# A change to a kernel

A Trainium2 kernel in Tile for eight cores. Each change is traced through the code before it is run; then its result is given, and at the end why.

## The inputs

From the reference program:

~~~python
kernel_name = 'mk_vit_tower_d1_tok_img256_2c0ea5'
~~~

The reference program's inputs, by name, type and shape, before any split over the cores:

~~~text
x: bfloat16 [4, 64, 512, 64]
L0_tok_W: bfloat16 [256, 1152]
L0_attn_W_qkv: bfloat16 [256, 768]
L0_attn_b_qkv: bfloat16 [768]
L0_attn_W_out: bfloat16 [256, 256]
L0_attn_b_out: bfloat16 [256]
L0_ffn_router_w: bfloat16 [8, 256]
L0_ffn_w1: bfloat16 [8, 256, 256]
L0_ffn_b1: bfloat16 [8, 256]
L0_ffn_w2: bfloat16 [8, 256, 256]
L0_ffn_b2: bfloat16 [8, 256]
~~~

## The kernel

This version passes the check below. Lines that stand in the diff are not repeated here, as marked.

~~~python
from contextlib import ExitStack
import ml_dtypes
import numpy as np
import concourse.bass as bass
import concourse.tile as tile
from concourse import mybir
from concourse.libnrt import PhysicalAddress, logical_to_physical_core_id
from concourse.replica_groups import get_dma_mask_from_physical
BF = mybir.dt.bfloat16
F32 = mybir.dt.float32
ACT = mybir.ActivationFunctionType
ALU = mybir.AluOpType
AX = mybir.AxisListType
PS = bass.MemoryType.PSUM
GROUPS = [list(range(8))]
ROWS = [
    (("R", 0), ("R", 8)), (("R", 2), ("R", 6)), (("R", 4), ("I", 4)), (("I", 2), ("I", 6)),
    (("R", 1), ("R", 7)), (("R", 3), ("R", 5)), (("I", 1), ("I", 7)), (("I", 3), ("I", 5)),
]
def _bf16(v):
    u = np.asarray(v, np.float32).view(np.uint32)
    r = (u + 0x7FFF + ((u >> 16) & 1)) & np.uint32(0xFFFF0000)
    return r.view(np.float32)
def _coef(kind, f, p):
    a = 2.0 * np.pi * ((f * p) % 16) / 16.0
    c = np.cos(a) if kind == "R" else -np.sin(a)
    return 0.0 if abs(c) < 1e-9 else c
def _dft_tables():
    scales = []
    for j in range(8):
        vals = sorted({abs(_coef(k, f, j)) for pr in ROWS for (k, f) in pr} - {0.0})
        s = np.linspace(1.0, 2.0, 20001)
        err = np.zeros_like(s)
        for v in vals:
            err = np.maximum(err, np.abs(_bf16((s * v).astype(np.float32)) / (s * v) - 1))
        scales.append(float(s[int(np.argmin(err))]))
    tab = np.zeros((8, 8, 2), np.float32)
    for j in range(8):
        for kt, pr in enumerate(ROWS):
            for h, (kind, f) in enumerate(pr):
                tab[j, kt, h] = _bf16(np.float32(scales[j] * _coef(kind, f, j)))
    return tab, scales
def _peer(arm, rank):
    node = arm.node_id_4
    logical = arm.logical - arm.logical % 8 + rank
    phys = logical_to_physical_core_id(logical, node, trn_type="TRN2")
    pa = PhysicalAddress.from_phys(phys, node_id=node)
    return pa, get_dma_mask_from_physical(arm.pa.phys, phys)
def _route(arm, src, dst):
    base, node = arm.logical - arm.logical % 8, arm.node_id_4
    a, b = (logical_to_physical_core_id(base + r, node, trn_type="TRN2") for r in (src, dst))
    return get_dma_mask_from_physical(a, b)
def input_shard_spec():
    return {"x": (("core_a", "core_b"), None, None, "hbm")}
def kernel(tc, ins, outs):
    nc = tc.nc
    x = ins["x"]
    out = outs[0]
    V, A, T, G, S = nc.vector, nc.scalar, nc.tensor, nc.gpsimd, nc.sync
    pid = nc.sync.partition_id()
    tab, scales = _dft_tables()
    cst = np.zeros((128, 128 + 64 + 64 + 4), np.float32)
    cst[:, 0:128] = np.eye(128)
    cst[:, 128:192] = np.concatenate([np.eye(64), np.eye(64)], 0)
    for j in range(8):
        for kt in range(8):
            col = 192 + (j // 2) * 16 + kt * 2 + j % 2
            sign = -1.0 if kt >= 4 and j % 2 else 1.0
            cst[0:64, col] = sign * tab[j, kt, 0]
            cst[64:128, col] = sign * tab[j, kt, 1]
    for p in range(36):
        cst[p, 256 + p % 4] = 1.0
    cst_d = nc.inline_tensor(cst.astype(ml_dtypes.bfloat16), name="dftconst")
    with ExitStack() as st:
        const = st.enter_context(tc.tile_pool(name="const", bufs=1))
        big = st.enter_context(tc.tile_pool(name="big", bufs=1))
        small = st.enter_context(tc.tile_pool(name="small", bufs=6))
        dram = st.enter_context(tc.tile_pool(name="dram", bufs=2, space=bass.MemoryType.DRAM))
        hA = big.tile([128, 16, 256], F32, name="hA")
        lnT = big.tile([128, 2, 2048], BF, name="lnT")
        q2T = big.tile([128, 2, 2048], BF, name="q2T")
        w1 = big.tile([128, 8, 2, 256], BF, name="w1")
        w2 = big.tile([128, 8, 2, 256], BF, name="w2")
        qp = st.enter_context(tc.tile_pool(name="qp", bufs=2))
        xst = ExitStack()
# ... lines 86 to 92 stand in the diff
        XR = [xp.tile([128, 8, 8, 32], BF, name=f"XR{c}") for c in range(4)]
        XA = xp.tile([128, 8, 32, 32], BF, name="XA")
        XB = xp.tile([128, 8, 32, 32], BF, name="XB")
        xr = x[0].rearrange("c (k q p) v -> q c k p v", k=32, q=2, p=8)
        Wqkv = const.tile([128, 2, 768], BF, name="Wqkv")
        Wo = const.tile([128, 2, 256], BF, name="Wo")
        for ch in range(4):
            ks = slice(8 * ch, 8 * ch + 8)
            S.dma_start(out=XR[ch][0:64], in_=xr[0, :, ks])
            A.dma_start(out=XR[ch][64:128], in_=xr[1, :, ks])
            if ch == 0:
# ... lines 104 to 131 stand in the diff
        scp = const.tile([128, 4], F32, name="scp")
        scm = const.tile([128, 4], F32, name="scm")
        for j in range(8):
            hs = slice(64 * (j % 2), 64 * (j % 2) + 64)
            G.memset(scp[hs, j // 2:j // 2 + 1], 1.0 / (4.0 * scales[j]))
            G.memset(scm[hs, j // 2:j // 2 + 1], -1.0 / (4.0 * scales[j]))
        WX = const.tile([128, 8, 256], BF, name="WX")
        Wqc = const.tile([128, 2, 256], BF, name="Wqc")
        WkA = const.tile([128, 2, 512], BF, name="WkA")
        bkv = const.tile([128, 512], BF, name="bkv")
        smT = const.tile([128, 38], BF, name="smT")
        b1f = const.tile([128, 16], F32, name="b1f")
        bq1 = const.tile([128, 2], F32, name="bq1")
        b2z = const.tile([128, 4, 256], BF, name="b2z")
        mskf = const.tile([128, 4], F32, name="mskf")
        kvr = const.tile([128, 516], F32, name="kvr")
        KVP = const.tile([128, 2, 258], F32, name="KVP")
        KVb = const.tile([128, 2, 256], BF, name="KVb")
        invn = const.tile([128, 16], F32, name="invn")
        def piece_even(ch, i):
            ks = slice(8 * ch, 8 * ch + 8)
            xq = XR[ch][:].rearrange("c k p v -> c p k v")
# ... lines 154 to 199 stand in the diff
                for par in range(2):
                    use = [kt for kt in range(4 * par, 4 * par + 4) if np.any(tab[2 * jp:2 * jp + 2, kt])]
                    for i, kt in enumerate(use):
                        T.matmul(pw[:, par, :], lhsT=M[:, 2 * kt:2 * kt + 2, :].rearrange("p q c -> p (q c)"),
                                 rhs=WT[:, kt, :], start=i == 0, stop=i == len(use) - 1)
                Es = prep.tile([128, 256], F32, name="Es", bufs=2)
# ... lines 206 to 263 stand in the diff
            ts = slice(512 * g, 512 * g + 512)
            q4 = []
            for c in range(2):
                pq = pqs[c]
                for h in range(2):
                    T.matmul(pq[:], lhsT=Wqc[:, h, 128 * c:128 * c + 128], rhs=lnT[:, h, ts],
                             start=h == 0, stop=h == 1)
                A.activation(q2T[:, c, ts], pq[:], ACT.Square, bias=bq1[:, c:c + 1], scale=1024.0)
                q4.append(qp.tile([128, 512], BF, name=f"q4{c}"))
                V.tensor_tensor(q4[c][:], q2T[:, c, ts], q2T[:, c, ts], ALU.mult)
            for tt in range(4):
                for c in range(2):
                    T.matmul(pn[:, tt:tt + 1], lhsT=q4[c][:, 128 * tt:128 * tt + 128],
                             rhs=ones[:, 0:1], start=c == 0, stop=c == 1)
            qs = small.tile([128, 4], F32, name="qs")
            V.tensor_scalar(qs[:], pn[:, 0:4], (1e-19 * 2.0 ** 20) ** 2, None, ALU.max)
            G.tensor_tensor(invn[:, 4 * g:4 * g + 4], qs[:], mhalf[:], ALU.pow)
# ... lines 281 to 287 stand in the diff
                for h in range(2):
                    T.transpose(PT[:, h, :], lnh[t][:, 128 * h:128 * h + 128], ident)
            def p_tok(t):
                j, o = t // 2, t % 2
                Xs = XA if o == 0 else XB
                for p in range(8):
                    T.matmul(PH[t % 3][:, 0:256], lhsT=Xs[:, p, 4 * j:4 * j + 4, :], rhs=WX[:, p, :],
                             start=p == 0, stop=p == 7)
            def p_keys(t):
                pk, ts = PK[t % 2], slice(128 * t, 128 * t + 128)
                T.matmul(pk[:, 0:512], lhsT=E0[:], rhs=bkv[:], start=True, stop=False)
                for h in range(2):
                    T.matmul(pk[:], lhsT=lnT[:, h, ts], rhs=WkA[:, h, :], start=False, stop=h == 1)
            def p_gram(t):
                for c in range(2):
# ... lines 303 to 309 stand in the diff
            def a_square(t):
                k2[t] = work.tile([128, 256], F32, name="k2")
                k2s[t] = small.tile([128, 1], F32, name="k2s")
                A.activation(k2[t][:], PK[t % 2][:, 0:256], ACT.Square, accum_out=k2s[t][:])
            def v_k2p(t):
                rk = small.tile([128, 1], F32, name="rk")
                V.tensor_scalar(k2s[t][:], k2s[t][:], 1e-7, None, ALU.add)
                V.reciprocal(rk[:], k2s[t][:])
                V.tensor_scalar(Zs[t % 4][:].rearrange("p (a f) -> p a f", a=4)[:, 0::3, :],
                                k2[t][:].rearrange("p (c f) -> p c f", c=2), rk[:], None, ALU.mult)
            def v_stats(t):
                st6 = small.tile([128, 6], F32, name="st6")
                V.bn_stats(st6[:], PH[t % 3][:, 0:256])
                mv[t] = small.tile([128, 2], F32, name="mv")
                V.bn_aggr(mv[t][:], st6[:])
            def v_vals(t):
                V.tensor_copy(Zs[t % 4][:, 128:384], PK[t % 2][:, 256:512])
            def v_h(t):
                V.tensor_tensor(hA[:, t, :], PH[t % 3][:, 0:256], boutb[:], ALU.add)
            def g_rstd(t):
                rstd[t] = small.tile([128, 1], F32, name="rstd")
                nmr[t] = small.tile([128, 1], F32, name="nmr")
                G.tensor_scalar(mv[t][:, 1:2], mv[t][:, 1:2], 1e-5, None, ALU.add)
                G.tensor_tensor(rstd[t][:], mv[t][:, 1:2], mhalf[:, 0:1], ALU.pow)
# ... lines 334 to 374 stand in the diff
                if c == 0:
                    A.activation(KVP[:, c, 0:256], psG[c][:, lo:lo + 256], ACT.Copy)
                else:
                    V.tensor_copy(KVP[:, c, 0:256], psG[c][:, lo:lo + 256])
                V.scalar_tensor_tensor(junk[:], psG[c][:, gr:gr + 128], 1.0, identf[:], ALU.mult, ALU.mult,
                                       accum_out=KVP[:, c, 256:257])
            G.memset(KVP[:, :, 257:258], 0.0)
            for arm in tc.SwitchCoreId([mybir.EngineType.Pool], n=256):
                pa, mask = _peer(arm, (arm.logical % 8) ^ 1)
                kcc.remote_dma(kvr[:], KVP[:].rearrange("p c f -> p (c f)"), remote_sem=kcc.sems[0],
                               pid=pa.pnc, routing_id=pa.rid, dma_engine_mask=mask)
                kcc.wait_inc(kcc.sems[0], bin(mask).count("1"), acquire=[kvr[:]])
            kvst.close()
            queries(0, [PH[0], PH[1]], PK[0])
            queries(1, [PH[2], PH[0]], PK[1])
            KVs = work.tile([128, 2, 258], F32, name="KVs", bufs=1)
            rn = small.tile([128, 2], F32, name="rn")
            kv2 = kvr[:].rearrange("p (c f) -> p c f", c=2)
            V.tensor_tensor(rn[:], KVP[:, :, 256], kv2[:, :, 256], ALU.add)
            V.tensor_scalar(rn[:], rn[:], 1e-24, None, ALU.max)
            G.tensor_tensor(rn[:], rn[:], mhalf[:, 0:2], ALU.pow)
            V.tensor_tensor(KVs[:, :, 0:256], KVP[:, :, 0:256], kv2[:, :, 0:256], ALU.add)
            for c in range(2):
                V.tensor_scalar(KVb[:, c, :], KVs[:, c, 0:256], rn[:, c:c + 1], 1.0 / 64.0, ALU.mult, ALU.mult)
# ... lines 399 to 411 stand in the diff
                G.memset(cw[:], 0.0)
# ... lines 413 to 437 stand in the diff
                        A.activation(l2[:], hA[:, 4 * g + tt, :], ACT.Identity, bias=s2[:, tt:tt + 1], scale=rs[:, tt:tt + 1])
                        for h in range(2):
# ... lines 440 to 448 stand in the diff
                    for h in range(2):
                        T.matmul(pL[:, tt, :], lhsT=xT[:, h, 128 * t:128 * t + 128], rhs=rw[:, h, :], start=h == 0, stop=h == 1)
                L = fp.tile([128, 4, 8], F32, name="L")
                V.tensor_copy(L[:], pL)
                sel, mx = [], []
                for i in range(2):
                    m = small.tile([128, 4], F32, name=f"m{i}")
                    V.tensor_reduce(m[:], L[:], AX.X, ALU.max)
                    eq = fp.tile([128, 4, 8], F32, name=f"eq{i}")
                    V.tensor_tensor(eq[:], L[:], m[:].unsqueeze(2).broadcast_to([128, 4, 8]), ALU.is_equal)
                    V.tensor_tensor(eq[:], eq[:], revi[:], ALU.mult)
                    r = small.tile([128, 4], F32, name=f"r{i}")
                    V.tensor_reduce(r[:], eq[:], AX.X, ALU.max)
                    V.tensor_tensor(eq[:], revi[:], r[:].unsqueeze(2).broadcast_to([128, 4, 8]), ALU.is_equal)
                    sel.append(eq)
                    mx.append(m)
                    if i == 0:
                        V.scalar_tensor_tensor(L[:], eq[:], -3.0e38, L[:], ALU.mult, ALU.add)
                gap = small.tile([128, 4], F32, name="gap")
                V.tensor_tensor(gap[:], mx[0][:], mx[1][:], ALU.subtract)
                th = small.tile([128, 4], F32, name="th")
                A.activation(th[:], gap[:], ACT.Tanh, scale=0.5)
                wt = [small.tile([128, 4], F32, name=f"wt{i}") for i in range(2)]
                V.tensor_scalar(wt[0][:], th[:], 0.5, 0.5, ALU.mult, ALU.add)
                V.tensor_scalar(wt[1][:], th[:], -0.5, 0.5, ALU.mult, ALU.add)
                for i in range(2):
                    V.tensor_tensor(sel[i][:], sel[i][:], wt[i][:].unsqueeze(2).broadcast_to([128, 4, 8]), ALU.mult)
                V.tensor_tensor(cw[:, 0:32].rearrange("p (e t) -> p t e", t=4), sel[0][:], sel[1][:], ALU.add)
                G.tensor_copy(cw[:, 32:36], s2[:])
                pc = PU[:, 0, 0, :]
                T.transpose(pc, cw[:], ident)
# ... lines 480 to 499 stand in the diff
                    rank = arm.logical % 8
                    if rank:
                        pa, mask = _peer(arm, 0)
                        occ.remote_dma(stg[:, rank, sl], stg[:, 0, sl], remote_sem=occ.sems[i],
                                       pid=pa.pnc, routing_id=pa.rid, dma_engine_mask=mask)
                    else:
# ... lines 506 to 552 stand in the diff
~~~

## The check

Each version is built for the chip and then run in the instruction-level simulator with its race detector on. The run must end, and the outputs must be finite and agree with the reference within bounds. A version can fail by a data race, a semaphore race, a deadlock, NaN or inf, wrong values, a read of memory that it has not written, or a refusal by the build. The simulator fills memory that was never written with NaN and refuses most reads of bytes that still belong to an earlier tile. Tile gives a tile its slot at its first write; tiles of one tag take their slots in the order in which the code first writes them, while other ready work may be reordered; a deadlock over slots is found when the kernel is built.

## Change 1, to the kernel above

~~~diff
--- before.py
+++ after.py
@@ -86,7 +86,7 @@
         xp = xst.enter_context(tc.tile_pool(name="xp", bufs=1))
         work = xst.enter_context(tc.tile_pool(name="work", bufs=3))
         cb = const.tile([128, 260], BF, name="cb")
-        A.dma_start(out=cb[:], in_=cst_d[:, :])
+        S.dma_start(out=cb[:], in_=cst_d[:, :])
         ident = cb[:, 0:128]
         Wn = const.tile([128, 2, 1152], BF, name="Wn")
         S.dma_start(out=Wn[:], in_=ins["L0_tok_W"][:, :].rearrange("(h p) f -> p h f", p=128))
@@ -104,28 +104,19 @@
                 S.dma_start(out=Wqkv[:], in_=ins["L0_attn_W_qkv"][:, :].rearrange("(h p) f -> p h f", p=128))
         S.dma_start(out=Wo[:], in_=ins["L0_attn_W_out"][:, :].rearrange("(h p) f -> p h f", p=128))
         sm = const.tile([38, 128], BF, name="sm")
-        G.dma_start(out=sm[0:16, :], in_=ins["L0_ffn_b1"][:, :].rearrange("e (h p) -> (e h) p", p=128))
-        G.dma_start(out=sm[16:22, :], in_=ins["L0_attn_b_qkv"][:].rearrange("(a p) -> a p", p=128))
-        G.dma_start(out=sm[22:38, :], in_=ins["L0_ffn_router_w"][:, :].rearrange("e (h p) -> (e h) p", p=128))
         bkrow = const.tile([1, 256], BF, name="bkrow")
-        G.dma_start(out=bkrow[:], in_=ins["L0_attn_b_qkv"][256:512].unsqueeze(0))
         boutb = const.tile([128, 256], BF, name="boutb")
-        G.dma_start(out=boutb[:], in_=ins["L0_attn_b_out"][:].partition_broadcast(128))
         xe = const.tile([64, 32], BF, name="xe")
-        G.dma_start(out=xe[:], in_=x[0, :, 511, :])
         b2r = const.tile([128, 256], BF, name="b2r")
         S.dma_start(out=w1[:], in_=ins["L0_ffn_w1"][:, :, :].rearrange("e (h p) f -> p e h f", p=128))
         S.dma_start(out=w2[:], in_=ins["L0_ffn_w2"][:, :, :].rearrange("e (h p) f -> p e h f", p=128))
         E0 = const.tile([128, 128], BF, name="E0")
-        G.memset(E0[:], 0.0)
-        G.memset(E0[0:1, :], 1.0)
+        V.memset(E0[:], 0.0)
+        V.memset(E0[0:1, :], 1.0)
         mhalf = const.tile([128, 4], F32, name="mhalf")
         G.memset(mhalf[:], -0.5)
         ones = const.tile([128, 128], BF, name="ones")
-        G.memset(ones[:], 1.0)
-        G.memset(b2r[:], 0.0)
-        G.memset(b2r[32:64, :], 1.0)
-        G.dma_start(out=b2r[0:32, :], in_=ins["L0_ffn_b2"][:, :].unsqueeze(1).broadcast_to([8, 4, 256]))
+        V.memset(ones[:], 1.0)
         identf = const.tile([128, 128], F32, name="identf")
         revi = const.tile([128, 4, 8], F32, name="revi")
         Zs = [work.tile([128, 512], BF, name=f"Z{i}", bufs=1) for i in range(4)]
@@ -154,46 +145,53 @@
             d, sl = i % 2, i // 2
             src = d ^ sl
             V.tensor_copy(XA[64 * d:64 * d + 64, sl::2, ks, :], xq[64 * src:64 * src + 64, d::2])
-        def piece_odd_first(ch, i):
+        def piece_odd_first(ch, q):
+            i, hf = q // 2, q % 2
             ks = slice(8 * ch, 8 * ch + 8)
             xq = XR[ch][:].rearrange("c k p v -> c p k v")
-            A.activation(XB[64 * i:64 * i + 64, i::2, ks, :], xq[64:128, i::2], ACT.Copy)
-        def piece_odd_second(ch, i):
+            sl = slice(i + 4 * hf, i + 4 * hf + 3, 2)
+            A.activation(XB[64 * i:64 * i + 64, sl, ks, :], xq[64:128, sl], ACT.Copy)
+        def piece_odd_second(ch, q):
+            i, hf = q // 2, q % 2
             xq = XR[ch][:].rearrange("c k p v -> c p k v")
             d, lo = 1 - i, 1 if ch == 0 else 0
-            G.tensor_copy(XB[64 * d:64 * d + 64, i::2, 8 * ch + lo - 1:8 * ch + 7, :], xq[0:64, d::2, lo:8, :])
+            dst = XB[64 * d:64 * d + 64, i + 4 * hf:i + 4 * hf + 3:2]
+            G.tensor_copy(dst[:, :, 8 * ch + lo - 1:8 * ch + 7, :], xq[0:64, d + 4 * hf:d + 4 * hf + 3:2, lo:8, :])
             if ch == 3:
-                G.tensor_copy(XB[64 * d:64 * d + 64, i::2, 31, :], xe[:].unsqueeze(1).broadcast_to([64, 4, 32]))
+                G.tensor_copy(dst[:, :, 31, :], xe[:].unsqueeze(1).broadcast_to([64, 2, 32]))
         with tc.tile_pool(name="prep", bufs=1) as prep, \
-                tc.tile_pool(name="mj", bufs=4) as mjp, \
                 tc.tile_pool(name="pps", bufs=1, space=PS) as pps:
-            swb = pps.tile([128, 4, 256], BF, name="swb")
-            swf = pps.tile([128, 2, 256], F32, name="swf")
+            warm = pps.tile([128, 512], F32, name="warm")
+            for _ in range(10):
+                T.matmul(warm[:], lhsT=E0[:], rhs=ones[:].unsqueeze(1).broadcast_to([128, 4, 128]), start=True, stop=True)
             WT = prep.tile([128, 8, 256], BF, name="WT")
             gidx = {("R", f): f for f in range(9)}
             gidx.update({("I", f): 9 + f for f in range(9)})
             Wg = Wn[:].rearrange("p h (g c) -> p h g c", c=64)
             Wp = prep.tile([128, 8, 2, 2, 64], BF, name="Wp")
             Ms = []
+            for jp in range(4):
+                M = prep.tile([128, 16, 64], BF, name=f"M{jp}")
+                cf = cb[:, 192 + 16 * jp:192 + 16 * jp + 16]
+                (V if jp < 1 else G).tensor_tensor(
+                    M[:], cf.unsqueeze(2).broadcast_to([128, 16, 64]),
+                    cb[:, 128:192].unsqueeze(1).broadcast_to([128, 16, 64]), ALU.mult)
+                Ms.append(M)
             for kt, (a, b) in enumerate(ROWS):
                 ga, gb = gidx[a], gidx[b]
                 V.tensor_copy(Wp[:, kt], Wg[:, :, ga:gb + 1:gb - ga, :])
-            for jp in range(4):
-                M = mjp.tile([128, 16, 64], BF, name="M")
-                cf = cb[:, 192 + 16 * jp:192 + 16 * jp + 16]
-                (V if jp < 2 else G).tensor_tensor(
-                    M[:], cf.unsqueeze(2).broadcast_to([128, 16, 64]),
-                    cb[:, 128:192].unsqueeze(1).broadcast_to([128, 16, 64]), ALU.mult)
-                Ms.append(M)
-            for kt in range(8):
-                pt = pps.tile([128, 256], BF, name="pt", bufs=2)
-                for h in range(2):
-                    T.transpose(pt[:, 128 * h:128 * h + 128],
-                                Wp[:, kt, h].rearrange("p g c -> p (g c)"), ident)
-                if kt % 2 == 0:
-                    A.activation(WT[:, kt, :], pt[:], ACT.Copy)
+            for k2 in range(4):
+                pt = pps.tile([128, 2, 256], BF, name="pt", bufs=3)
+                for i in range(2):
+                    for h in range(2):
+                        T.transpose(pt[:, i, 128 * h:128 * h + 128],
+                                    Wp[:, 2 * k2 + i, h].rearrange("p g c -> p (g c)"), ident)
+                if k2 % 2 == 0:
+                    A.activation(WT[:, 2 * k2:2 * k2 + 2, :], pt[:], ACT.Copy)
                 else:
-                    V.tensor_copy(WT[:, kt, :], pt[:])
+                    V.tensor_copy(WT[:, 2 * k2:2 * k2 + 2, :], pt[:])
+            for i in range(4):
+                piece_even(0, i)
             for jp in range(4):
                 M = Ms[jp]
                 pw = pps.tile([128, 2, 256], F32, name="pw", bufs=4)
@@ -206,58 +204,23 @@
                 A.activation(Es[:], pw[:, 0, :], ACT.Identity, scale=scp[:, jp:jp + 1])
                 for sl, sc in enumerate((scp, scm)):
                     V.scalar_tensor_tensor(WX[:, 2 * jp + sl, :], pw[:, 1, :], sc[:, jp:jp + 1], Es[:], ALU.mult, ALU.add)
-            for i in range(4):
-                piece_even(0, i)
-            for i in range(2):
-                piece_odd_first(0, i)
-                piece_odd_second(0, i)
-            G.tensor_copy(identf[:], ident)
-            G.tensor_copy(mskf[:], cb[:, 256:260])
-            for e in range(8):
-                G.memset(revi[:, :, e], float(8 - e))
-            T.transpose(swb[:, 0, 0:38], sm[:], cb[0:38, 0:38])
-            A.activation(smT[:], swb[:, 0, 0:38], ACT.Copy)
-            A.activation(b1f[:], smT[:, 0:16], ACT.Copy)
-            msum = prep.tile([128, 2, 2], F32, name="msum")
+            for q in range(4):
+                piece_odd_first(0, q)
+                piece_odd_second(0, q)
+            msum = const.tile([128, 2, 2], F32, name="msum")
             mj = prep.tile([128, 256], BF, name="mjunk")
             for t in (1, 0):
                 for h in range(2):
                     A.activation(mj[:], Wqkv[:, h, 256 * t:256 * t + 256], ACT.Copy, scale=1.0 / 256.0,
                                  accum_out=msum[:, h, t:t + 1])
-            for h in range(2):
-                V.tensor_scalar(WkA[:, h, 0:256], Wqkv[:, h, 256:512], msum[:, h, 1:2], None, ALU.subtract)
-            bks = prep.tile([1, 2], F32, name="bks")
-            A.activation(mj[0:1, :], bkrow[:], ACT.Copy, scale=1.0 / 256.0, accum_out=bks[:, 0:1])
             G.memset(bkv[:], 0.0)
-            V.tensor_scalar(bkv[0:1, 0:256], bkrow[:], bks[:, 0:1], None, ALU.subtract)
-            WvT = prep.tile([128, 2, 256], BF, name="WvT")
-            for c in range(2):
-                for h in range(2):
-                    T.transpose(swb[:, 1 + c, 128 * h:128 * h + 128],
-                                Wqkv[:, h, 512 + 128 * c:512 + 128 * c + 128], ident)
-                A.activation(WvT[:, c, :], swb[:, 1 + c, :], ACT.Copy)
-            for h in range(2):
-                for c in range(2):
-                    T.matmul(swf[:, h, :], lhsT=WvT[:, c, 128 * h:128 * h + 128], rhs=Wo[:, c, :],
-                             start=c == 0, stop=c == 1)
-                A.activation(WkA[:, h, 256:512], swf[:, h, :], ACT.Copy)
-            bvB = prep.tile([128, 2, 128], BF, name="bvB")
-            bvf = prep.tile([128, 2], F32, name="bvf")
-            G.tensor_copy(bvf[:], smT[:, 20:22])
-            for c in range(2):
-                G.tensor_scalar(bvB[:, c, :], ones[:], bvf[:, c:c + 1], None, ALU.mult)
-            for c in range(2):
-                T.matmul(swf[:, 0, :], lhsT=bvB[:, c, :], rhs=Wo[:, c, :], start=c == 0, stop=c == 1)
-            V.tensor_copy(bkv[0:1, 256:512], swf[0:1, 0, :])
-            for h in range(2):
-                G.tensor_scalar(Wqc[:, h, :], Wqkv[:, h, 0:256], msum[:, h, 0:1], None, ALU.subtract)
-            T.matmul(swf[:, 1, 0:2], lhsT=ones[:], rhs=smT[:, 16:18], start=True, stop=True)
-            bm = prep.tile([128, 2], F32, name="bm")
-            A.activation(bm[:], swf[:, 1, 0:2], ACT.Copy, scale=1.0 / 256.0)
-            G.tensor_tensor(bm[:, 0:1], bm[:, 0:1], bm[:, 1:2], ALU.add)
-            G.tensor_scalar(bq1[:], smT[:, 16:18], bm[:, 0:1], 1024.0, ALU.subtract, ALU.mult)
-            for tt in range(4):
-                G.tensor_scalar(b2z[:, tt, :], b2r[:], mskf[:, tt:tt + 1], None, ALU.mult)
+            G.dma_start(out=sm[0:16, :], in_=ins["L0_ffn_b1"][:, :].rearrange("e (h p) -> (e h) p", p=128))
+            G.dma_start(out=sm[16:22, :], in_=ins["L0_attn_b_qkv"][:].rearrange("(a p) -> a p", p=128))
+            G.dma_start(out=sm[22:38, :], in_=ins["L0_ffn_router_w"][:, :].rearrange("e (h p) -> (e h) p", p=128))
+            G.dma_start(out=bkrow[:], in_=ins["L0_attn_b_qkv"][256:512].unsqueeze(0))
+            G.dma_start(out=boutb[:], in_=ins["L0_attn_b_out"][:].partition_broadcast(128))
+            G.dma_start(out=xe[:], in_=x[0, :, 511, :])
+            bks = const.tile([1, 2], F32, name="bks")
         kvst = ExitStack()
         kcc = kvst.enter_context(tc.collective(replica_groups=GROUPS, shared_outs=[kvr[:]], sems=1, stream="kv"))
         def queries(g, pqs, pn):
@@ -281,7 +244,7 @@
         with tc.tile_pool(name="s1ps", bufs=1, space=PS, reuse_waits="tile") as sp:
             psG = [sp.tile([128, 512], F32, name=f"psG{c}") for c in range(2)]
             PH = [sp.tile([128, 512], F32, name=f"PH{i}") for i in range(3)]
-            PT = sp.tile([128, 2, 128], BF, name="PT")
+            PT = sp.tile([128, 4, 128], BF, name="PT")
             PK = [sp.tile([128, 512], F32, name=f"PK{i}") for i in range(2)]
             mv, lnh, nmr, rstd, k2, k2s = {}, {}, {}, {}, {}, {}
             def p_trans(t):
@@ -303,7 +266,7 @@
                     T.matmul(psG[c][:, 0:384], lhsT=Zs[t % 4][:, 384 * c:384 * c + 128],
                              rhs=Zs[t % 4][:, 128 * c:128 * c + 384], start=t == 0, stop=t == 15)
             def a_lnT(t):
-                A.activation(lnT[:, :, 128 * t:128 * t + 128], PT[:], ACT.Copy)
+                A.activation(lnT[:, :, 128 * t:128 * t + 128], PT[:, 0:2, :], ACT.Copy)
             def a_norm(t):
                 lnh[t] = work.tile([128, 256], BF, name="lnh")
                 A.activation(lnh[t][:], PH[t % 3][:, 0:256], ACT.Identity, bias=nmr[t][:], scale=rstd[t][:])
@@ -334,41 +297,84 @@
                 G.tensor_scalar(nmr[t][:], mv[t][:, 0:1], rstd[t][:], -1.0, ALU.mult, ALU.mult)
             def g_hv(t):
                 G.tensor_tensor(hA[:, t, :], hA[:, t, :], Zs[t % 4][:, 128:384], ALU.add)
+            WvT = work.tile([128, 2, 256], BF, name="WvT", bufs=1)
+            bm = work.tile([128, 2], F32, name="bm", bufs=1)
+            junkr = work.tile([1, 256], BF, name="junkr", bufs=1)
+            G.memset(b2r[:], 0.0)
+            G.memset(b2r[32:64, :], 1.0)
+            def small_weights():
+                T.transpose(PT[:, 0, 0:38], sm[:], cb[0:38, 0:38])
+                A.activation(smT[:], PT[:, 0, 0:38], ACT.Copy)
+                A.activation(b1f[:], smT[:, 0:16], ACT.Copy)
+                for c in range(2):
+                    for h in range(2):
+                        T.transpose(PT[:, 2 * c + h, :], Wqkv[:, h, 512 + 128 * c:512 + 128 * c + 128], ident)
+                A.activation(WvT[:].rearrange("p c f -> p (c f)"), PT[:].rearrange("p c f -> p (c f)"), ACT.Copy)
+                for h in range(2):
+                    for c in range(2):
+                        T.matmul(psG[0][:, 256 * h:256 * h + 256], lhsT=WvT[:, c, 128 * h:128 * h + 128], rhs=Wo[:, c, :],
+                                 start=c == 0, stop=c == 1)
+                for c in range(2):
+                    T.matmul(psG[1][0:1, 0:256], lhsT=smT[:, 20 + c:21 + c], rhs=Wo[:, c, :], start=c == 0, stop=c == 1)
+                T.matmul(psG[1][:, 256:258], lhsT=ones[:], rhs=smT[:, 16:18], start=True, stop=True)
+                A.activation(bm[:], psG[1][:, 256:258], ACT.Copy, scale=1.0 / 256.0)
+                for h in range(2):
+                    V.tensor_scalar(WkA[:, h, 0:256], Wqkv[:, h, 256:512], msum[:, h, 1:2], None, ALU.subtract)
+                A.activation(junkr[:], bkrow[:], ACT.Copy, scale=1.0 / 256.0, accum_out=bks[:, 0:1])
+                V.tensor_scalar(bkv[0:1, 0:256], bkrow[:], bks[:, 0:1], None, ALU.subtract)
+                A.activation(WkA[:, :, 256:512], psG[0][:].rearrange("p (h f) -> p h f", h=2), ACT.Copy)
+                V.tensor_copy(bkv[0:1, 256:512], psG[1][0:1, 0:256])
+            def late_weights(i):
+                if i == 0:
+                    G.dma_start(out=b2r[0:32, :], in_=ins["L0_ffn_b2"][:, :].unsqueeze(1).broadcast_to([8, 4, 256]))
+                    G.tensor_tensor(bm[:, 0:1], bm[:, 0:1], bm[:, 1:2], ALU.add)
+                    G.tensor_scalar(bq1[:], smT[:, 16:18], bm[:, 0:1], 1024.0, ALU.subtract, ALU.mult)
+                    G.tensor_copy(identf[:], ident)
+                    G.tensor_copy(mskf[:], cb[:, 256:260])
+                    for e in range(8):
+                        G.memset(revi[:, :, e], float(8 - e))
+                elif i < 3:
+                    G.tensor_scalar(Wqc[:, i - 1, :], Wqkv[:, i - 1, 0:256], msum[:, i - 1, 0:1], None, ALU.subtract)
+                else:
+                    tt = i - 3
+                    G.tensor_scalar(b2z[:, tt, :], b2r[:], mskf[:, tt:tt + 1], None, ALU.mult)
             E = mybir.EngineType
             with tc.manual_schedule(engines={E.PE, E.Activation, E.DVE, E.Pool}):
+                piece_odd_second(1, 0)
                 for s in range(19):
                     ch, i = s // 4 + 1, s % 4
                     t2 = 2 <= s < 18
-                    if s < 12:
-                        if i < 2:
-                            piece_odd_second(ch, i)
                     if t2:
                         p_trans(s - 2)
                         a_lnT(s - 2)
                     if s < 16:
                         p_tok(s)
+                    if s == 1:
+                        small_weights()
                     if 1 <= s < 17:
                         a_norm(s - 1)
-                    if s < 12 and i % 2 == 0:
-                        piece_odd_first(ch, i // 2)
                     if t2:
                         p_keys(s - 2)
                         a_square(s - 2)
-                    if s >= 3:
+                    if s < 12:
+                        piece_odd_first(ch, i)
+                    if 3 <= s < 19:
+                        v_vals(s - 3)
                         v_k2p(s - 3)
+                        g_hv(s - 3)
+                    if s < 11:
+                        piece_odd_second((s + 1) // 4 + 1, (s + 1) % 4)
+                    if s < 16:
+                        v_stats(s)
+                        g_rstd(s)
                     if s < 12:
                         piece_even(ch, i)
                     if s < 16:
-                        v_stats(s)
-                        g_rstd(s)
-                    if s >= 3:
+                        v_h(s)
+                    if 3 <= s < 19:
                         p_gram(s - 3)
-                    if t2:
-                        v_vals(s - 2)
-                    if s < 16:
-                        v_h(s)
-                    if t2:
-                        g_hv(s - 2)
+                    if 11 < s < 19:
+                        late_weights(s - 12)
             junk = work.tile([128, 128], F32, name="junk", bufs=1)
             for c in range(2):
                 lo, gr = (128, 0) if c == 0 else (0, 256)
@@ -399,13 +405,13 @@
         xst.close()
         late = st.enter_context(tc.tile_pool(name="late", bufs=1))
         stg = late.tile([128, 8, 4096], BF, name="stg")
-        xT = late.tile([128, 2, 2048], BF, name="xT")
+        xT = lnT
         ov = out[:, :, :].flatten().rearrange("(r v j k x) -> k v r j x", r=8, v=32, j=8, k=4, x=512)
         with tc.tile_pool(name="fps", bufs=1, space=PS, reuse_waits="tile") as sp, \
                 tc.tile_pool(name="ffn", bufs=2) as fp, \
-                tc.collective(replica_groups=GROUPS, shared_outs=[stg[:]], sems=5, stream="out") as occ:
+                tc.collective(replica_groups=GROUPS, shared_outs=[stg[:]], sems=6, stream="out") as occ:
             state = {}
-            PB = sp.tile([128, 512], F32, name="PB")
+            PB = sp.tile([128, 2, 256], F32, name="PB")
             PU = sp.tile([128, 2, 2, 128], BF, name="PU")
             def prelim(g):
                 cw = fp.tile([128, 128], BF, name="cw")
@@ -413,25 +419,26 @@
                 rs = small.tile([128, 4], F32, name="rs")
                 s2 = small.tile([128, 4], F32, name="s2")
                 s1 = small.tile([128, 4], F32, name="s1")
-                acc = sp.tile([128, 4, 256], F32, name="acc", bufs=2)
-                for tt in range(4):
-                    for c in range(2):
-                        T.matmul(acc[:, tt, :], lhsT=q2T[:, c, 512 * g + 128 * tt:512 * g + 128 * tt + 128], rhs=KVb[:, c, :],
-                                 start=c == 0, stop=c == 1)
-                yield
-                for tp in range(2):
+                def stats(tp):
                     ps = slice(2 * tp, 2 * tp + 2)
                     mvg = small.tile([128, 2, 2], F32, name="mvg")
                     for i in range(2):
                         t = 4 * g + 2 * tp + i
-                        V.scalar_tensor_tensor(hA[:, t, :], acc[:, 2 * tp + i, :], invn[:, t:t + 1], hA[:, t, :], ALU.mult, ALU.add)
+                        for c in range(2):
+                            T.matmul(PB[:, i, :], lhsT=q2T[:, c, 128 * t:128 * t + 128], rhs=KVb[:, c, :],
+                                     start=c == 0, stop=c == 1)
+                    for i in range(2):
+                        t = 4 * g + 2 * tp + i
+                        V.scalar_tensor_tensor(hA[:, t, :], PB[:, i, :], invn[:, t:t + 1], hA[:, t, :], ALU.mult, ALU.add)
+                    for i in range(2):
+                        t = 4 * g + 2 * tp + i
                         st6 = small.tile([128, 6], F32, name="st6")
                         V.bn_stats(st6[:], hA[:, t, :])
                         V.bn_aggr(mvg[:, i, :], st6[:])
                     V.tensor_scalar(rs[:, ps], mvg[:, :, 1], 1e-5, None, ALU.add)
                     G.tensor_tensor(rs[:, ps], rs[:, ps], mhalf[:, 0:2], ALU.pow)
                     V.scalar_tensor_tensor(s2[:, ps], mvg[:, :, 0], -1.0, rs[:, ps], ALU.mult, ALU.mult)
-                    yield
+                def norm(tp):
                     for i in range(2):
                         tt = 2 * tp + i
                         l2 = fp.tile([128, 256], BF, name="l2")
@@ -440,9 +447,16 @@
                             T.transpose(PU[:, h, i, :], l2[:, 128 * h:128 * h + 128], ident)
                     t0 = 512 * g + 256 * tp
                     A.activation(xT[:, :, t0:t0 + 256], PU[:].rearrange("p h t k -> p h (t k)"), ACT.Copy)
-                    yield
-                G.tensor_scalar(s1[:], rs[:], 1.0, None, ALU.add)
-                pL = PB[:, 0:32].rearrange("p (t e) -> p t e", t=4)
+                stats(0)
+                yield
+                stats(1)
+                yield
+                norm(0)
+                yield
+                norm(1)
+                V.tensor_scalar(s1[:], rs[:], 1.0, None, ALU.add)
+                yield
+                pL = PB[:, 0, 0:32].rearrange("p (t e) -> p t e", t=4)
                 rw = smT[:, 22:38].rearrange("p (e h) -> p h e", h=2)
                 for tt in range(4):
                     t = 4 * g + tt
@@ -480,20 +494,37 @@
                 cT = fp.tile([128, 128], BF, name="cT")
                 V.tensor_copy(cT[:], pc)
                 cB = fp.tile([128, 8, 512], BF, name="cB")
-                if g == 0:
+                cd = dram.tile([32, 128], BF, name="cd")
+                A.dma_start(out=cd[:, :], in_=cT[0:32, :])
+                A.dma_start(out=cB[:].rearrange("p e t -> p (e t)"),
+                            in_=cd[:, :].rearrange("a b -> (a b)").partition_broadcast(128))
+                state[g] = (cT, cB, s1)
+                yield
+            hTs = {}
+            def up(g, e):
+                ts = slice(512 * g, 512 * g + 512)
+                hT = fp.tile([128, 2, 512], BF, name="hT", bufs=14)
+                for m in range(2):
+                    pg = sp.tile([128, 512], F32, name="pg", bufs=3)
+                    for h in range(2):
+                        T.matmul(pg[:], lhsT=w1[:, e, h, 128 * m:128 * m + 128], rhs=xT[:, h, ts], start=h == 0, stop=h == 1)
+                    A.activation(hT[:, m, :], pg[:], ACT.Gelu, bias=b1f[:, 2 * e + m:2 * e + m + 1])
+                V.tensor_tensor(hT[:], hT[:], state[g][1][:, e, :].unsqueeze(1).broadcast_to([128, 2, 512]), ALU.mult)
+                hTs[g, e] = hT
+            def down(g, tts):
+                cT, _, s1 = state[g]
+                acc = sp.tile([128, 2, 256], F32, name="acc", bufs=3)
+                T.matmul(acc[:, 0:len(tts), :], lhsT=cT[:], rhs=b2z[:, tts[0]:tts[-1] + 1, :],
+                         start=True, stop=False, skip_group_check=True)
+                for i, tt in enumerate(tts):
                     for e in range(8):
-                        pc = PB
-                        for tt in range(4):
-                            T.matmul(pc[:, 128 * tt:128 * tt + 128], lhsT=ident[:, 4 * e + tt:4 * e + tt + 1].broadcast_to([128, 128]),
-                                     rhs=cT[:], start=True, stop=True)
-                        V.tensor_copy(cB[:, e, :], pc[:])
-                else:
-                    cd = dram.tile([32, 128], BF, name="cd")
-                    S.dma_start(out=cd[:, :], in_=cT[0:32, :])
-                    S.dma_start(out=cB[:].rearrange("p e t -> p (e t)"),
-                                in_=cd[:, :].rearrange("a b -> (a b)").partition_broadcast(128))
-                state[g] = (acc, cT, cB, s1)
-                yield
+                        for m in range(2):
+                            T.matmul(acc[:, i, :], lhsT=hTs[g, e][:, m, 128 * tt:128 * tt + 128], rhs=w2[:, e, m, :],
+                                     start=False, stop=e == 7 and m == 1, skip_group_check=True)
+                    yield
+                for i, tt in enumerate(tts):
+                    V.scalar_tensor_tensor(stg[:, 0, 1024 * g + 256 * tt:1024 * g + 256 * tt + 256], hA[:, 4 * g + tt, :],
+                                           s1[:, tt:tt + 1], acc[:, i, :], ALU.mult, ALU.add)
             def chunk(i, g, lo, n):
                 sl = slice(1024 * g + lo, 1024 * g + lo + n)
                 for arm in tc.SwitchCoreId([mybir.EngineType.Pool], n=256):
@@ -506,47 +537,35 @@
                         occ.wait_entry_barrier(synchronizes=[stg[:, 1:8, sl]])
                         inc = sum(bin(_route(arm, r, 0)).count("1") for r in range(1, 8))
                         occ.wait_inc(occ.sems[i], inc, acquire=[stg[:, 1:8, sl]])
+                step = min(n, 512)
                 with tc.If(pid == 0):
-                    for jj in range(lo // 512, (lo + n) // 512):
+                    for c0 in range(lo, lo + n, step):
                         for k in range(4):
-                            S.dma_start(out=ov[k, :, :, 2 * g + jj, :],
-                                        in_=stg[32 * k:32 * k + 32, :, 1024 * g + 512 * jj:1024 * g + 512 * jj + 512])
+                            S.dma_start(out=ov[k, :, :, 2 * g + c0 // 512, c0 % 512:c0 % 512 + step],
+                                        in_=stg[32 * k:32 * k + 32, :, 1024 * g + c0:1024 * g + c0 + step])
             for _ in prelim(0):
                 pass
             for g in (2, 3):
-                queries(g, [sp.tile([128, 512], F32, name="pg", bufs=2) for _ in range(2)], PB)
+                queries(g, [sp.tile([128, 512], F32, name="pg", bufs=3) for _ in range(2)],
+                        sp.tile([128, 512], F32, name="acc", bufs=3))
+            pre = prelim(1)
+            for e in range(8):
+                up(0, e)
+                next(pre, None)
             for g in range(4):
-                nxt = prelim(g + 1) if g < 3 else iter(())
-                acc, cT, cB, s1 = state.pop(g)
-                ts = slice(512 * g, 512 * g + 512)
-                for tp in range(2):
-                    T.matmul(acc[:, 2 * tp:2 * tp + 2, :], lhsT=cT[:], rhs=b2z[:, 2 * tp:2 * tp + 2, :],
-                             start=True, stop=False, skip_group_check=True)
-                hs = {}
-                for e in range(9):
-                    if e < 8:
-                        hT = fp.tile([128, 2, 512], BF, name="hT", bufs=5)
-                        for m in range(2):
-                            pg = sp.tile([128, 512], F32, name="pg", bufs=2)
-                            for h in range(2):
-                                T.matmul(pg[:], lhsT=w1[:, e, h, 128 * m:128 * m + 128], rhs=xT[:, h, ts], start=h == 0, stop=h == 1)
-                            A.activation(hT[:, m, :], pg[:], ACT.Gelu, bias=b1f[:, 2 * e + m:2 * e + m + 1])
-                        hS = fp.tile([128, 2, 512], BF, name="hS", bufs=3)
-                        V.tensor_tensor(hS[:], hT[:], cB[:, e, :].unsqueeze(1).broadcast_to([128, 2, 512]), ALU.mult)
-                        hs[e] = hS
-                    if e:
-                        hS = hs.pop(e - 1)
-                        for tt in range(4):
-                            for m in range(2):
-                                T.matmul(acc[:, tt, :], lhsT=hS[:, m, 128 * tt:128 * tt + 128], rhs=w2[:, e - 1, m, :],
-                                         start=False, stop=e == 8 and m == 1, skip_group_check=True)
-                    if e < 8:
-                        next(nxt, None)
-                for tt in range(4):
-                    V.scalar_tensor_tensor(stg[:, 0, 1024 * g + 256 * tt:1024 * g + 256 * tt + 256], hA[:, 4 * g + tt, :],
-                                           s1[:, tt:tt + 1], acc[:, tt, :], ALU.mult, ALU.add)
+                pre = prelim(g + 2) if g < 2 else iter(())
                 if g < 3:
+                    e = 0
+                    for tts in ((0, 1), (2, 3)):
+                        for _ in down(g, tts):
+                            up(g + 1, e)
+                            next(pre, None)
+                            up(g + 1, e + 1)
+                            next(pre, None)
+                            e += 2
                     chunk(g, g, 0, 1024)
                 else:
-                    chunk(3, 3, 0, 512)
-                    chunk(4, 3, 512, 512)
+                    for i, (tts, lo, n) in enumerate((((0, 1), 0, 512), ((2,), 512, 256), ((3,), 768, 256))):
+                        for _ in down(g, tts):
+                            pass
+                        chunk(3 + i, g, lo, n)
~~~

### Trace

1. The hunks in order.
 - `cb` load moves from `A` to `S`.
 - Six small `G.dma_start` loads move to the end of the prep block, and the `b2r` one into `late_weights`. `E0`, `ones` memsets move to `V`.
 - `piece_odd_first/second` take `q` in 0..3, covering half as much of `XB` each.
 - Prep: `swb`, `swf` leave; `warm` (10 matmuls), `pt` of two `kt` with 3 bufs, four tags `M0..M3`; `msum`, `bks` go to `const`.
 - `PT` grows to [128,4,128]; `small_weights` (s==1) uses `PT`, `psG`; `late_weights` runs for s 12..18.
 - The manual loop shifts `v_vals`, `g_hv` to `s-3` and reorders the pieces.
 - `xT = lnT`; `sems=6`; `PB` becomes [128,2,256].
 - `prelim` computes attention in `PB`; `cB` always goes through DRAM; `up`/`down` with `hT` bufs=14, `acc` and `pg` bufs=3.
 - `chunk` stores with `step`; the tail has three chunks.

2. Prep PSUM. `warm` takes 512×4 = 2 KiB, one bank; `pt` 1 KiB padded to a bank, ×3; `pw` 2 KiB ×4. The total is 8 banks of 8. `warm` reads `E0` and `ones`, both filled by `V.memset` before, and its result is never read. Its `rhs` is [128,4,128] with step 0 against a flat 512-column output: 512 columns on both sides. Whether the builder wants equal ranks is not printed; the passing `p_tok` gives a 3-D `lhsT` to a flat output, but that is the other operand. A small open risk.

3. `pt[:, i, 128h:...]` from `Wp[:, 2*k2+i, h]` copied to `WT[:, 2*k2:2*k2+2, :]` keeps the old (kt, column) layout. The loop name `k2` is later rebound by `mv, lnh, nmr, rstd, k2, k2s = {}, ...` before any dictionary use, so it is harmless.

4. Pieces. `q` = 0,1,2,3 gives (i,hf) = (0,0),(0,1),(1,0),(1,1). `sl` gives p = {0,2},{4,6},{1,3},{5,7}, together the old `i::2`. In the second function the source starts at `d + 4*hf`: {1,3},{5,7},{0,2},{4,6}, matching the old `d::2`. For ch 3, `dst[:, :, 31, :]` is [64,2,32], equal to the `xe` broadcast.

5. Is a chunk of `XB` late for `p_tok`? The second half writes k = 8ch-1..8ch+6. `p_tok(3)` reads k 4..7, so k=7 needs `piece_odd_second(1, 0..3)`: q=0 stands before the loop and `(s+1)//4+1, (s+1)%4` gives (1,1),(1,2),(1,3) at s=0,1,2. All precede s=3. `p_tok(7)` needs (2,0..3): s=3..6. `p_tok(11)` needs (3,0..3): s=7..10, and `s < 11` stops there. `p_tok(4)` needs `piece_even(1, 0..3)` at s=0..3; `p_tok(5)` needs the first halves at the same steps. `p_tok(15)` reads k 28..31, complete since s=11 at the latest. Closed.

6. `small_weights` at s=1, before `p_keys(0)` at s=2. The inputs include `sm`, `bkrow` (DMAs already written in the code above), `Wqkv`, `Wo`, `msum` (filled in prep, now in `const`, so it outlives prep). `PT[:, 2*c+h, :]` flattened equals `WvT[:, c, 128h..]`. `psG[0]` gets two finished groups: by the Trainium skill's PSUM page a starting matmul clears written bits of the bank, not data, so half h=0 survives the start of h=1. `psG[1][0:1, 0:256]` is a finished M=1 group before the `ones` matmul clears the bank's bits. It computes sum over p of bias × `Wo`, which equals row 0 of the old `bvB` product. `bkv` rows 1..127 come from `G.memset(bkv[:], 0.0)`; both halves of row 0 are written. `p_gram(0)` later starts `psG` with `start=t == 0`, after the reads in `WkA` and `bkv` copies.

7. `late_weights(0..6)` at s=12..18: `bm`, `bq1`, `identf`, `mskf`, `revi`, then `Wqc` h=0,1, then `b2z` tt=0..3. `b2r` has zeros, then ones at 32:64, then the DMA into 0:32, before s=15 reads it. The first users of `bq1` and `Wqc` (`queries(0)`), of `identf` (the KVP block) and of `b2z` outside `late_weights` (`down`) stand after the loop. `s < 19` reaches i=6, so tt=3 exists.

8. Pipeline order. At step s `p_keys(s-2)` writes `PK[(s-2)%2]`, while `v_vals(s-3)` reads the other one; `PK[(s-3)%2]` is rewritten only at s+1, after it in code. `p_gram(s-3)` follows both `Zs` writers. `Zs` is reused four tiles later, after `g_hv` and `p_gram`. `PH[s%3]` is rewritten at s+3, after `a_norm` at s+1. Can fixed per-engine order deadlock? Every producer stands before its consumer in code, and slots (`k2` 3, `lnh` 3, `small` 6) are freed within two steps. Closed.

9. Does `xT = lnT` destroy something still read? `prelim(0)` writes columns 0..511, read last by `queries(0)`, which is earlier. `queries(2)`, `queries(3)` read 1024..2047 and stand before `prelim(2)`. `prelim(1)` writes 512..1023 after `queries(1)`. `lnT` lives in `big`, not closed. Closed.

10. FFN PSUM: `PB` 1, `PU` 1, `pg` 3, `acc` 3, total 8. `PB[:, 0]` is finished before `PB[:, 1]` starts. `stats(1)` waits for the first reads of `PB` by the tracked dependencies.

11. `down`: the bias matmul with `start=True` covers `acc[:, 0:len(tts), :]`, 512 or 256 columns; everything after adds with `start=False`. No other start touches that bank meanwhile, since `acc` has its own slot. Values match the old sum.

12. `hT` slots, 14. Before g=0: 8 live. tt=0 adds e 0,1 (10), tt=1 adds 2,3 (12), tt=2 adds 4,5 (14). Then tt=3's matmuls, the last reads of all `hTs[0, *]`, stand before `up(1,6)`, the 15th. So slot 0 frees without waiting on anything later. g=1 repeats it: 8 plus 6. Exactly enough.

13. `prelim` has five yields; each driver gives eight `next` calls. In g=0, the fifth call (routing of 2) falls after tt=2. It writes `cT(2)` over the slot of `cT(0)`, whose last read is the bias matmul of `down(0,(2,3))`, already before it. `cB(2)` takes `cB(0)`'s slot, last read in `up(0,7)`. `state[1]` is ready before `up(1,0)`, `state[2]` and `state[3]` one group ahead. The `cd` write and read on `A` are linked by the DRAM tile, and flat index 512e+128tt+p matches `cB[:, e, t]`.

14. SBUF in this phase: const about 28128, big 49152, small about 3840, `qp` 4096, `stg` 65536, `fp` 47872 (hT 28672, cB 16384, the rest 2816). The sum is about 198624 B against about 208 KiB (the Trainium skill's SBUF page). It fits with about 14 KiB.

15. Chunks: indices 0,1,2 then 3,4,5 use `occ.sems[0..5]`, six of six. For n=256, lo=768: `c0//512` = 1, `c0%512` = 256, so `ov` gets x 256..511 and `stg` 768..1023: [32,8,256] on both sides. lo=512 gives x 0..255. Each column is stored once, and each semaphore serves one chunk.

16. No fault was found. The riskiest new access is the 15th `hT`, closed by tt=3's matmuls standing before `up(g + 1, e)` with e=6; next comes `XB` k=7, closed by `piece_odd_second(1, 0)` before the loop. The operand rank of the warm matmul stays as a small residue. The forecast is a pass.

Verdict before the run: it passes the check (chance of passing: 85 in 100).

### Result

The version passed the check.

## Why change 1 passed

A near version read memory that it had not written, or went out of bounds:

~~~text
concourse.bass_interp.WorkerFailure: Worker process crashed during simulation: 1 (exit code 1), 2 (exit code 1), 3 (exit code 1), 4 (exit code 1), 5 (exit code 1), 6 (exit code 1), 7 (exit code 1), 8 (exit code 1)
Worker 1 raised RuntimeError: Attempt to read data for sbuf tensor XB_130 (id: 18) accessed memory that's partially uninitialized
(The other workers' errors are in this exception's `raised`, and on stderr.)
~~~

From that version to this one:

~~~diff
--- before.py
+++ after.py
@@ -341,4 +341,5 @@
             E = mybir.EngineType
             with tc.manual_schedule(engines={E.PE, E.Activation, E.DVE, E.Pool}):
+                piece_odd_second(1, 0)
                 for s in range(19):
                     ch, i = s // 4 + 1, s % 4
@@ -362,6 +363,6 @@
                         v_k2p(s - 3)
                         g_hv(s - 3)
-                    if s < 12:
-                        piece_odd_second(ch, i)
+                    if s < 11:
+                        piece_odd_second((s + 1) // 4 + 1, (s + 1) % 4)
                     if s < 16:
                         v_stats(s)
~~~

`p_tok(3)` reads `XB` at k 4 to 7 (`4 * j:4 * j + 4`, j = 1) for every p. The k = 7 plane on the shifted half comes from `piece_odd_second(1, q)`, whose destination starts at `8 * ch + lo - 1` = 7. Change 1 splits that copy from two calls into four, so all four must stand before `p_tok(3)`.

The near version called `piece_odd_second(ch, i)` after `p_tok(s)` in each step. Call (1, 3) then came at s = 3, behind `p_tok(3)`. Partitions 0 to 63, p = 5 and 7, k = 7 were unwritten when that matmul read them. This fits "sbuf tensor XB_130" being "partially uninitialized"; the message does not name the reader, but in the printed code only `p_tok` reads `XB`, and `p_tok(3)` is the first call that reaches an unwritten plane.

This version issues `piece_odd_second(1, 0)` before the loop and `piece_odd_second((s + 1) // 4 + 1, (s + 1) % 4)` inside it. Calls (1, 1) to (1, 3) fall at s = 0 to 2, (2, 0) to (2, 3) at s = 3 to 6, and (3, 0) to (3, 3) at s = 7 to 10, ahead of `p_tok(3)`, `p_tok(7)` and `p_tok(11)`.

The deciding rule comes from the message and the code: a read traced before its writer gets no wait on that writer. No chip run is shown.

The trace in hindsight. The forecast was right. Step 5 decided it: it placed the writers of k = 7 at the pre-loop call and s = 0, 1, 2, and repeated the count for `p_tok(7)` and `p_tok(11)`. Step 16 names that access, though only as the second risk. The pass settles for the simulator the doubt of steps 2 and 16 about the warm matmul's [128,4,128] operand against a flat output. Step 8's absence of deadlock assumed how the fixed per-engine order behaves; the build and run bear it out.

To carry over. When a staging copy that shifts data across a chunk border is split into more pieces spread over loop steps, check that its last piece is issued before the first reader of the border element, including readers earlier in the same step.
